# A change to a kernel

A Trainium2 kernel in raw Bass. Each change is traced through the code before it is run; then its result is given, and at the end why.

## The inputs

From the reference program:

~~~python
kernel_name = 'mk_xattn_ffn_d1_seqx_r4_6728f7'
~~~

The reference program's inputs, by name, type and shape:

~~~text
x: float32 [4, 1024, 256]
ctx_1024: float32 [4, 64, 256]
L0_xattn_Wq: float32 [256, 256]
L0_xattn_bq: float32 [256]
L0_xattn_Wk: float32 [256, 256]
L0_xattn_bk: float32 [256]
L0_xattn_Wv: float32 [256, 256]
L0_xattn_bv: float32 [256]
L0_ffn_gate_w: float32 [256, 8]
L0_ffn_w1: float32 [8, 256, 1024]
L0_ffn_w2: float32 [8, 1024, 256]
~~~

## The kernel

This version passes the check below. Parts that the changes do not touch are left out, as marked.

~~~python
from contextlib import ExitStack
import concourse.bass as bass
from concourse import mybir
F32 = mybir.dt.float32
F32R = mybir.dt.float32r
F16 = mybir.dt.float16
I32 = mybir.dt.int32
I16 = mybir.dt.int16
ALU = mybir.AluOpType
ACT = mybir.ActivationFunctionType
AX = mybir.AxisListType
P = 128
# ... lines 13 to 17 left out
def build(nc, x, xT, ctxT_in, Wq, WkT, Wv, WvT, bv, small, w1, w2, out):
    B, T, C = x.shape
    S = ctxT_in.shape[1] // B
# ... lines 21 to 23 left out
    NC = B * TC
    KC = C // P
    HC = H // P
    GT = 4
    NG = NC // GT
    GB = TC // GT
    LB = CAP // P
    UB = 2
    NU = B // UB
    NL = UB * LB
    UT = NL * P
    ST = NU * HC
    SL = P // B
    NB = CAP // SL
    assert NB == NU * NL and SL == 32
# ... lines 39 to 41 left out
    HB = B // 2
# ... lines 43 to 49 left out
    assert UB == HB and NU == 2
    SF = P // HB
    assert CAP == SF * NL
# ... lines 53 to 58 left out
    with ExitStack() as stack:
        def sb(name, shape, dt):
            return stack.enter_context(nc.sbuf_tensor(name, shape, dt))
        def sem(name):
            return stack.enter_context(nc.semaphore(name))
        bank = [stack.enter_context(nc.psum_tensor(f"bank{i}", [P, 512], F32)) for i in range(4)]
        wide = stack.enter_context(nc.psum_tensor("wide", [P, 4, 512], F32))
        bank += [wide[:, i] for i in range(4)]
        identf = sb("identf", [P, P], F32)
        onesb = sb("onesb", [P, P], F16)
        before = sb("before", [P, P], F16)
# ... lines 70 to 102 left out
        w1raw = raw[:, 0:2].rearrange("p a k n -> p (a k n)").rearrange("p (k h) -> p k h", k=KC)
        w2raw = raw[:, 2:4].rearrange("p a k n -> p (a k n)").rearrange("p (j d) -> p j d", j=HC)
        assert KC * H == 2 * KC * GP and HC * C == 2 * KC * GP
        rs1 = sb("rs1", [P, NC], F32)
        ysb = [sb(f"ysb{g}", [P, NL, C], F32) for g in range(NU)]
        assert NL == GT
# ... lines 109 to 147 left out
        own_first = sb("own_first", [P, HB, NL], F32)
        base_first = sb("base_first", [P, 2], F32)
        tok_first = sb("tok_first", [P, 2, NL, HB], F32)
        slot_first = sb("slot_first", [P, SF, TC], I16)
        in_first = sb("in_first", [P, HB, NL, TC], F16)
        val_first = sb("val_first", [P, HB, NL, TC], F16)
        hot_first = sb("hot_first", [P, HB, SF, TC], F16)
        sidx = sb("sidx", [P, NB], I32)
        w1hi = sb("w1hi", [P, HC, KC, P], F32R)
        w1lo = sb("w1lo", [P, HC, KC, P], F32R)
        w2both = sb("w2both", [P, HC, 2, C], F32R)
        w2hi, w2lo = w2both[:, :, 0], w2both[:, :, 1]
        xg = [sb(f"xg{g}", [P, NL, CX], F32) for g in range(NU)]
        pcol = [sb(f"pcol{g}", [P, NL], F32) for g in range(NU)]
        xhi = [sb(f"xhi{g}", [P, KC, UT], F32R) for g in range(NU)]
        xlo = [sb(f"xlo{g}", [P, KC, UT], F32R) for g in range(NU)]
# ... lines 164 to 170 left out
        x_loaded = [sem(f"x_loaded{g}") for g in range(NG)]
        xT_loaded = [sem(f"xT_loaded{g}") for g in range(NG)]
# ... lines 173 to 204 left out
        rows_stored = [sem(f"rows_stored{h}") for h in range(2)]
        rows_added = sem("rows_added")
        settled = sem("settled")
        xn_stored = [sem(f"xn_stored{h}") for h in range(2)]
# ... lines 209 to 245 left out
        own_set = sem("own_set")
        own_ready = sem("own_ready")
        gidx_ready = sem("gidx_ready")
        sidx_ready = sem("sidx_ready")
        raw_loaded = sem("raw_loaded")
        w1_hi = sem("w1_hi")
        w2_hi = sem("w2_hi")
        w1_split = sem("w1_split")
        w2_split = sem("w2_split")
        gathered = [sem(f"gathered{g}") for g in range(NU)]
# ... lines 256 to 270 left out
        y_ready = sem("y_ready")
# ... lines 272 to 274 left out
        def keep_wait(eng, passed):
            eng.sem_inc(passed, 1)
# ... lines 277 to 280 left out
        def rows_of(g):
            return x_all[:].rearrange("p b c d -> p (b c) d")[:, bass.ts(g, GT), :]
# ... lines 283 to 286 left out
        def attended_bank(g, i):
            if g == NG - 2:
                return bank[i] if i < 3 else wide[:, 0]
            if g == NG - 1:
                return wide[:, i + 1] if i < 3 else bank[3]
            return wide[:, i]
        def score_bank(g):
            return bank[g % 2][:, 0:GT * SX].rearrange("p (i s) -> p i s", i=GT)
        def counts(h):
            return bank[3 * h][:, 0:1]
        def floors(h):
            return bank[1 + h][:, 0:HB * E]
        def bases(n):
            return bank[3][:, 0:n * 2 * B].rearrange("p (e m b) -> p e m b", e=n, m=2)
        def first_bases(h):
            return bank[4 - 2 * h][:, 0:2 * HB].rearrange("p (m b) -> p m b", m=2)
        def first_list(h):
            return bank[5 - 2 * h][:, 0:HB * NL]
# ... lines 305 to 308 left out
        def part(s, last):
            if last and s >= HC:
                n = UT // 2
                at = (s - HC) // HC * n
                return 1, s % HC, slice(at, at + n), n
            return s // HC, s % HC, slice(0, UT), UT
        def h_at(s, last):
            return 4 if last and s == steps_of(last) - 1 else s % 4
        def joined(g, last):
            return not (last and g == NU - 1)
        def y_tile(i):
            return bank[4 + i]
        def rows_done(g, e, i):
            return NL * (NU * e + g) + i + 1
        FIRST = NL // 2
        UF = FIRST * P
        def first_bank(k, rest):
            return bank[(4 if rest else 6) + k][:, 0:UF]
        def gathered_rows(g, e):
            return 16 * NL * (e + 1) - (16 * FIRST if g == 0 else 0)
        def is_first(e):
            return isinstance(e, int) and e == 0
        def next_step(e):
            return 11 if is_first(e) else 10
# ... lines 333 to 341 stand in the diff
            return x_all[:].rearrange("p b c d -> p (b c) d")[:, bass.ts(g, GT), 0:C]
        def extra_cols(g):
            return x_all[:].rearrange("p b c d -> p (b c) d")[:, bass.ts(g, GT), C:CX]
        def run_experts(eng, body):
            body(0, False)
            with eng.Fori(1, E - 1) as e:
                body(e, False)
            body(E - 1, True)
        block = stack.enter_context(nc.Block())
        @block.sync
        def _(sp):
            x_g = x.rearrange("b (p q c) d -> p b q c d", q=GB, c=GT)
            xT_g = xT.rearrange("(k p) b n -> p k b n", p=P)
            sp.dma_start(wkT[:], WkT.rearrange("(k p) d -> p k d", p=P)).then_inc(kv_loaded, 16)
            sp.dma_start(wq_sb[:], Wq.rearrange("(k p) d -> p k d", p=P)).then_inc(q_loaded, 16)
            def load_turned(g):
                sp.dma_start(raw[:, g % 4], xT_g[:, :, g // GB, g % GB * GP:(g % GB + 1) * GP]).then_inc(xT_loaded[g], 16)
            for g in range(NG):
                sp.dma_start(xcols(g), x_g[:, g // GB, g % GB]).then_inc(x_loaded[g], 16)
                if g == 1:
                    sp.dma_start(wv_sb[:], Wv.rearrange("(k p) d -> p k d", p=P)).then_inc(v_loaded, 16)
                    sp.dma_start(bv_ext[:, 0:C], bv.rearrange("(a d) -> a d", a=1)).then_inc(v_loaded, 16)
                    sp.dma_start(wvT[:, :, 0:C], WvT.rearrange("(k p) d -> p k d", p=P)).then_inc(v_loaded, 16)
                if g < 4:
# ... lines 366 to 370 left out
            def store_rows(g):
                sp.wait_ge(x1_ready, GT * (g + 1))
                sp.dma_start(out_g[:, g // GB, g % GB], xcols(g)).then_inc(rows_stored[g // (NG // 2)], 16)
            for g in range(4, NG):
# ... lines 375 to 379 left out
            for g in range(NG):
                if g == NG - 3:
                    sp.wait_ge(scored, NG)
                    sp.dma_start(w1raw[:], w1[0].rearrange("(k p) h -> p k h", p=P)).then_inc(raw_loaded, 16)
                    sp.dma_start(w2raw[:], w2[0].rearrange("(k p) d -> p k d", p=P)).then_inc(raw_loaded, 16)
                store_rows(g)
            for b in range(B):
                sp.wait_ge(xn2_ready, GB * (b + 1) + b // HB + 1)
                sp.dma_start(xn_v[:, b], x_all[:, b]).then_inc(xn_stored[b // HB], 16)
            def load_next(e, last):
                if not last:
                    sp.wait_ge(w2_split, HC * (e + 1))
                    if is_first(e):
                        sp.wait_ge(gathered[1], gathered_rows(1, e))
                    sp.dma_start(w1raw[:], w1_v[:, e + 1]).then_inc(raw_loaded, 16)
                    sp.dma_start(w2raw[:], w2_v[:, e + 1]).then_inc(raw_loaded, 16)
# ... lines 396 to 398 left out
            sp.wait_ge(rows_added, 16 * NU * NL * E)
        @block.gpsimd
        def _(pool):
# ... lines 402 to 429 left out
            for g in range(NG):
                pool.wait_ge(stats1, g + 1)
                s = columns_of(st1, g)
                pool.tensor_tensor(apart[:], s[:, :, 1], s[:, :, 4], ALU.subtract).then_inc(var1, 1)
# ... lines 434 to 451 left out
            def gather(g, first=0):
                keep_wait(pool, pool_passed)
                for i in range(NL):
                    at = bass.IndirectOffsetOnAxis(ap=gidx[:, g * NL + i:g * NL + i + 1], axis=0)
                    pool.indirect_dma_start(out=xg[g][:, i, :], out_offset=None, in_=xn_dram,
                                            in_offset=at).then_inc(first_gathered if i < first else gathered[g], 16)
            def scatter(g, e):
                for i in range(NL):
                    pool.wait_ge(y_ready, NL + rows_done(g, e, i))
                    keep_wait(pool, pool_passed)
                    at = bass.IndirectOffsetOnAxis(ap=sidx[:, g * NL + i:g * NL + i + 1], axis=0)
                    pool.indirect_dma_start(out=out_rows, out_offset=at, in_=ysb[g][:, i, :], in_offset=None,
                                            compute_op=ALU.add).then_inc(rows_added, 16)
            pool.memset(own[:], 0.0).then_inc(own_set, 1)
            pool.memset(own_first[:], 0.0).then_inc(own_set, 1)
            pool.wait_ge(own_set, 2)
            for b in range(B):
                at = slice(b * SL, (b + 1) * SL)
                pool.memset(own[at, b], 1.0).then_inc(own_set, 1)
                pool.memset(own_base[at, :], float(b * T)).then_inc(own_set, 1)
            pool.wait_ge(own_set, 2 + 2 * B)
            for b in range(HB):
                at = slice(b * SF, (b + 1) * SF)
# ... lines 475 to 484 stand in the diff
                    pool.wait_ge(xg_turned, 2 * NU * e + 4)
                    pool.wait_ge(pcol_ready, 2 * e + 2)
                    gather(0)
                pool.wait_ge(sidx_ready, e + 1)
                scatter(0, e)
                if not last:
                    gather(1)
                scatter(1, e)
# ... lines 493 to 501 stand in the diff
            act.dma_start(ctxT[:], ctxT_in.rearrange("(k p) s -> p k s", p=P)).then_inc(kv_loaded, 16)
            act.dma_start(small_sb[:], small).then_inc(small_loaded, 16)
            act.wait_ge(consts, N_CONST)
            act.activation(warm[:], neghalf[:, 0:1], ACT.Exp)
            def keys():
                act.wait_ge(small_loaded, 16)
                act.wait_ge(folded, 1)
                act.activation(kT[:, 0], bank[3][:, 0:256], ACT.Identity, bias=bk_sb[:, 0:1]).then_inc(kT0_ready, 1)
            def folded_keys():
                for k in range(KC):
                    act.wait_ge(folded, 4 + k)
                    act.activation(qk[:, k, :, 0:S], wide[:, k, 0:B * S].rearrange("p (b s) -> p b s", b=B),
                                   ACT.Copy, scale=float(CS)).then_inc(qk_ready, 1)
                act.wait_ge(folded, 6)
                act.activation(qk_bias[:].rearrange("p b s -> p (b s)"), wide[:, 3, 0:B * S], ACT.Copy).then_inc(qk_bias_ready, 1)
            def folded_values():
                act.wait_ge(folded, 7)
                act.activation(wvT[:, :, C:CX], wide[:, 2, 16:16 + KC * EX].rearrange("p (k s) -> p k s", k=KC),
                               ACT.Copy).then_inc(wvT_ready, 1)
                act.activation(bv_ext[:, C:CX], wide[0:1, 2, 64:64 + EX], ACT.Copy).then_inc(wvT_ready, 1)
            def values(q):
                src = (wide[:, 0], bank[2])[q]
                act.wait_ge(folded, 8 + q)
                act.activation(v_sb[:, 2 * q], src[0:S, 0:VX], ACT.Copy).then_inc(v_ready, 1)
                act.activation(v_odd[S:P, q], src[S:P, 0:VX], ACT.Copy).then_inc(v_ready, 1)
            def copy_turned(g):
                act.wait_ge(prb_turned, g + 1)
                wait_count(act, attended, g - 1)
                act.activation(prbT[g % 2][:], bank[3][0:S, :], ACT.Copy).then_inc(prbT_ready, 1)
# ... lines 531 to 551 left out
            for g in range(NG - 2):
# ... lines 553 to 563 left out
            copy_turned(NG - 1)
            for g in range(NG - 3, NG):
# ... lines 566 to 576 left out
            act.wait_ge(rows_stored[0], 16 * (NG // 2))
# ... lines 578 to 584 left out
            act.wait_ge(rows_stored[1], 16 * (NG // 2))
            act.wait_ge(nb2_ready, 2)
            keep_probabilities(1)
            with act.Fori(NG // 2, NG) as g:
                normalise(g)
            act.activation(warm[:], neghalf[:, 0:1], ACT.Gelu)
            def w1_part(j, n):
                act.activation(w1hi[:, j], w1raw[:, :, bass.ts(j, P)], ACT.Copy).then_inc(w1_hi, 1)
            def w2_part(j, n):
                act.activation(w2hi[:, j], w2raw[:, j], ACT.Copy).then_inc(w2_hi, 1)
# ... lines 595 to 599 left out
            def x_part(g, k, n, src=2):
                act.wait_ge(xg_turned, n)
                act.activation(xhi[g][:, k], bank[src][:], ACT.Copy).then_inc(x_hi, 1)
            def gelu(s, n, last):
# ... lines 604 to 607 left out
                act.activation(hraw[s % 2][:, 0:width], bank[s % 2][:, 0:width], ACT.Gelu).then_inc(gelu_done, 1)
            def y_rows(g, e, last, lo, hi):
                if lo == 0:
                    act.wait_ge(pcol_ready, 2 * e + g + 1)
                if g == 0:
                    act.wait_ge(settled, e + 1)
                for i in range(lo, hi):
# ... lines 615 to 618 left out
                    else:
                        act.activation(ysb[g][:, i, :], y_tile(i)[:, 0:C], ACT.Copy,
                                       scale=pcol[g][:, i:i + 1]).then_inc(y_ready, 1)
# ... lines 622 to 629 left out
            def expert(e, last):
                for s in range(steps_of(last)):
                    if s in (turn_step(e), turn_step(e) + 1):
                        k = s - turn_step(e)
                        x_part(1, k, 2 * NU * e + 3 + k)
                    if s in (next_step(e), next_step(e) + 1) and not last:
                        x_part(0, s - next_step(e), 2 * NU * (e + 1) + s - next_step(e) + 1)
# ... lines 637 to 645 left out
                    if s > HC and not last:
                        j = s - HC - 1
                        act.wait_ge(ff2_done, (HC - 1) * (NU * e + 1) + j + 1)
# ... lines 649 to 651 left out
                    if s % HC == HC - 1:
                        if last and s >= HC:
                            half_of = (s - HC) // HC
                            y_rows(1, e, last, half_of * NL // 2, (half_of + 1) * NL // 2)
                        else:
                            y_rows(s // HC, e, last, 0, NL)
            run_experts(act, expert)
        @block.tensor
        def _(pe):
# ... lines 661 to 663 left out
            for _ in range(34):
                pe.matmul(bank[2][:, 0:P], onesb[:], onesb[:], start=True, stop=True)
            pe.wait_ge(kv_loaded, 32)
            for m in range(KC):
                for k in range(KC):
                    t = pe.matmul((bank[3][:, 0:256], wide[:, 3, 0:256])[m], wkT[:, k, m * P:(m + 1) * P], ctxT[:, k, :],
# ... lines 670 to 699 left out
            def values(q):
                dst = (wide[:, 0], bank[2])[q]
# ... lines 702 to 704 left out
            def keep_warm(dst, n):
                for _ in range(n):
                    turn(dst[:, 0:P], identf[:])
# ... lines 708 to 716 left out
            def turn_prb(g):
# ... lines 718 to 720 left out
                for i in range(GT):
                    t = turn(bank[3][0:S, i * P:(i + 1) * P], prb[g % 2][:, i, :])
                t.then_inc(prb_turned, 1)
            def attend(g):
                pe.wait_ge(prbT_ready, g + 1)
                if g == NG - 2:
                    pe.wait_ge(score_ready, NG)
                    pe.wait_ge(extra_ready, NG)
                elif g == NG - 1:
                    pe.wait_ge(x1_ready, GT * (NG - 2))
                    pe.wait_ge(prbT_ready, NG)
                else:
                    wait_count(pe, x1_ready, GT * g)
                for i in range(GT):
                    if g == NG - 2 and i == 3:
# ... lines 736 to 738 left out
                    if g >= NG - 2 and i == GT // 2 - 1:
# ... lines 740 to 750 left out
            for g in range(NG):
                if g + 2 < NG:
                    scores(g + 2)
                if g + 1 < NG:
# ... lines 755 to 757 left out
                elif g < NG - 2:
# ... lines 759 to 783 left out
            def second_half(n):
                count(1, 0, n)
                count(1, 1, n)
                raise_floor(1, n)
# ... lines 788 to 798 left out
            def rank_first(h):
                pe.wait_ge(first_summed, h + 1)
                sums = upto_first[:, h, :, :, TC - 1]
                o = first_bases(h)
                pe.matmul(o, before[:], sums, start=True, stop=False, skip_group_check=True)
                pe.matmul(o[:, 1], onesb[:], sums[:, 0], start=False, stop=True,
                          skip_group_check=True).then_inc(first_ranked, 1)
            def list_first(h):
                pe.wait_ge(first_tok_ready, h + 1)
                for c in range(TC):
                    if c % HT == 0:
                        pe.wait_ge(first_onehot, 2 * h + 1 + c // HT)
                    t = pe.matmul(first_list(h), hot_first[:, :, :, c].rearrange("p b s -> p (b s)"),
                                  val_first[:, :, :, c].rearrange("p b l -> p (b l)"), start=(c == 0), stop=(c == TC - 1))
                t.then_inc(first_listed, 1)
            for n in range(3):
                first_half(n)
            both_counted(3, 0)
            both_raised(4, 0)
            count(1, 0, 1)
            count(1, 1, 1)
            both_raised(5, 1)
            both_counted(6, 2)
            both_raised(7, 2)
            both_counted(8, 3)
            both_raised(9, 3)
            count(1, 0, 4)
            rank_first(0)
            count(1, 1, 4)
            raise_floor(1, 4)
# ... lines 829 to 835 stand in the diff
                o = bases(E - 1)
                pe.matmul(o, before[:], sums, start=True, stop=False, skip_group_check=True)
                pe.matmul(o[:, :, 1], onesb[:], sums[:, :, 0], start=False, stop=True,
                          skip_group_check=True).then_inc(ranked, 1)
            def list_expert(e):
                pe.wait_ge(tok_ready, e)
                pe.wait_ge(onehot_ready, e)
                for c in range(TC):
                    t = pe.matmul(bank[3][:, 0:B * NB], onehot[:, :, :, c].rearrange("p b s -> p (b s)"),
                                  tok_val[:, :, :, c].rearrange("p b l -> p (b l)"),
                                  start=(c == 0), stop=(c == TC - 1))
                t.then_inc(listed, 1)
            def turn_rows(g, k, n, src=None):
                if src is None:
                    pe.wait_ge(x_split, n)
                for i in range(NL):
                    t = turn(bank[src or 2][:, i * P:(i + 1) * P], xg[g][:, i, k * P:(k + 1) * P])
                t.then_inc(xg_turned, 1)
            def ff1(s, n, e, last=False):
                g, j, cols, width = part(s, last)
                if j == 0:
                    pe.wait_ge(x_hi, 2 * NU * e + 2 * (g + 1))
                if g == 0:
                    pe.wait_ge(w1_split, HC * e + j + 1)
# ... lines 860 to 862 left out
                for w, xx in ((w1hi, xhi), (w1lo, xhi), (w1hi, xlo)):
                    if j == 0 and xx is xlo:
                        pe.wait_ge(x_split, 2 * NU * e + 2 * (g + 1))
                    for k in range(KC):
                        t = pe.matmul(bank[s % 2][:, 0:width], w[:, j, k, :], xx[g][:, k, cols], start=(m == 0), stop=(m == 5))
                        m += 1
                t.then_inc(ff1_done, 1)
            def ff2_tile(s, i, e, last):
# ... lines 871 to 873 left out
                if j == 0:
                    pe.wait_ge(y_ready, rows_done(g, e, i))
                if not joined(g, last):
                    for m, (hh, w) in enumerate(((hhi, w2hi), (hhi, w2lo), (hlo, w2hi))):
# ... lines 878 to 883 left out
                def by_lo():
                    return pe.matmul(y[:, 0:C], hlo[h_at(s, last)][:, at], w2hi[:, j, :], start=False, stop=False,
# ... lines 886 to 891 left out
            def ff2(s, n, e, last):
                g, j, cols, width = part(s, last)
                if g == 0:
                    pe.wait_ge(w2_split, HC * e + j + 1)
                pe.wait_ge(h_split, n + 1)
                for i in range(cols.start // P, cols.stop // P):
                    t = ff2_tile(s, i, e, last)
                    if j == HC - 1:
                        t.then_inc(tile_done, 1)
                if j < HC - 1:
                    t.then_inc(ff2_done, 1)
            def first_turn(k, rest):
                for i in range(FIRST):
                    t = turn(first_bank(k, rest)[:, i * P:(i + 1) * P],
                             xg[0][:, i + (FIRST if rest else 0), k * P:(k + 1) * P])
                t.then_inc(xg_turned if rest else first_turned, 1)
            def first_cols(rest):
                return slice(UF, UT) if rest else slice(0, UF)
            def first_high(s, rest):
                cols = first_cols(rest)
                pe.wait_ge(w1_split, s + 1)
                for w in (w1hi, w1lo):
                    for k in range(KC):
                        pe.matmul(bank[s][:, cols], w[:, s, k, :], xhi[0][:, k, cols], start=(w is w1hi and k == 0), stop=False)
            def first_low(s, rest):
                cols = first_cols(rest)
                for k in range(KC):
                    pe.wait_ge(x_split if rest else first_split, k + 1)
                    t = pe.matmul(bank[s][:, cols], w1hi[:, s, k, :], xlo[0][:, k, cols], start=False, stop=(k == KC - 1))
                return t
# ... lines 922 to 944 stand in the diff
                for s in (b, c, z):
                    ff1(s, ST * e + s, e, True)
                for s in (o, a, b, c):
                    pe.wait_ge(h_split, ST * e + s + 1)
                    ff2_tile(s, NL - 2, e, True)
                ff2_tile(o, NL - 1, e, True)
                pe.wait_ge(h_split, ST * e + z + 1)
                ff2_tile(z, NL - 2, e, True).then_inc(tile_done, 1)
                for s in (a, b, c, z):
                    t = ff2_tile(s, NL - 1, e, True)
                t.then_inc(tile_done, 1)
            def expert(e, last):
                steps = steps_of(last)
                for s in range(steps):
# ... lines 959 to 979 stand in the diff
                        turn_rows(0, s - next_step(e), 2 * NU * (e + 1) + s - next_step(e))
                    if s == list_step(e) and not last:
                        list_expert(e + 1)
                    ff2(s, ST * e + s, e, last)
            run_experts(pe, expert)
        @block.vector
        def _(dve):
            dve.wait_ge(consts, N_CONST)
            dve.tensor_reduce(same_pair[0:NQ], identf[0:NQ, 0:NQ].rearrange("p (k n) -> p n k", k=KT), AX.X,
                              ALU.add).then_inc(pair_ready, 1)
            dve.wait_ge(pair_ready, 1)
            for r in range(ROUNDS):
                dve.tensor_scalar(raise_by[0:NQ, r], same_pair[0:NQ], float(2 ** (BITS - RB * (r + 1))), None,
                                  ALU.mult).then_inc(raise_ready, 1)
            dve.wait_ge(q_loaded, 16)
            dve.tensor_reduce(wq_mean[:], wq_sb[:], AX.X, ALU.add).then_inc(wq_summed, 1)
            dve.wait_ge(wq_summed, 1)
            dve.tensor_scalar(wq_mean[:], wq_mean[:], 1.0 / C, None, ALU.mult).then_inc(wq_summed, 1)
            dve.wait_ge(wq_summed, 2)
            for k in range(KC):
                dve.tensor_scalar(wq_sb[:, k], wq_sb[:, k], wq_mean[:, k:k + 1], None, ALU.subtract).then_inc(wq_ready, 1)
            dve.wait_ge(small_loaded, 16)
            dve.wait_ge(folded, 2)
            dve.tensor_scalar(kT[:, 1], wide[:, 3, 0:256], bk_sb[:, 1:2], None, ALU.add).then_inc(kT1_ready, 1)
            dve.wait_ge(folded, 3)
            for k in range(KC):
                dve.tensor_tensor(qk[:, k, :, S:S + E], gate_sb[:, k].unsqueeze(1).to_broadcast([P, B, E]),
                                  wide[:, 2, 0:E].unsqueeze(1).to_broadcast([P, B, E]),
                                  ALU.subtract).then_inc(gate_ready, 1)
# ... lines 1009 to 1039 left out
            def add_late(g):
                n, late = GT // 2, g - (NG - 2)
                dve.wait_ge(extra_ready, g + 1)
                dve.wait_ge(x1_ready, GT * g)
                for h in range(2):
# ... lines 1045 to 1047 left out
                    for i in range(h * n, (h + 1) * n):
                        dve.wait_ge(rinv_ready, NG - 2 + GT * late + i + 1)
# ... lines 1050 to 1053 left out
            def under_max(lo, hi, n):
                dve.wait_ge(soft, 3 * n + 1)
                dve.tensor_tensor(logits[:, lo:hi], gate_cols(lo, hi), gmax[:, lo:hi].unsqueeze(2).to_broadcast([P, hi - lo, E]),
                                  ALU.subtract).then_inc(soft, 1)
# ... lines 1058 to 1084 left out
            for g in range(NG - 2):
                scale_scores(g + 2)
                row_max(g + 2)
                if g + 4 < NG:
                    tile_stats(g + 4)
                if g == NG - 3:
# ... lines 1091 to 1097 left out
            add_late(NG - 2)
            add_late(NG - 1)
# ... lines 1100 to 1127 left out
            def w1_rest(j, n):
                dve.wait_ge(w1_hi, n + 1)
                dve.tensor_tensor(w1lo[:, j], w1raw[:, :, bass.ts(j, P)], w1hi[:, j].bitcast(F32),
                                  ALU.subtract).then_inc(w1_split, 1)
# ... lines 1132 to 1141 left out
            def above(h):
                dve.wait_ge(floor_taken[h], 1)
                dve.tensor_tensor(pairs(above_found[:, h]), pairs(upper[:, h]),
                                  half(found, h).rearrange("p b e -> p (b e)").unsqueeze(1).to_broadcast([P, TC, HB * E]),
                                  ALU.subtract).then_inc(above_ready[h], 1)
# ... lines 1147 to 1203 left out
            def token_rows(h):
                full = [P, HB, NL, TC]
                dve.wait_ge(first_blocks, 2 * (h + 1))
                dve.tensor_tensor(in_first[:], block_no[:, 0:NL].unsqueeze(1).to_broadcast(full),
# ... lines 1208 to 1210 left out
                dve.tensor_tensor(val_first[:], in_first[:], tok_no[:, 0:NL].unsqueeze(1).to_broadcast(full),
                                  ALU.mult).then_inc(first_tok_ready, 1)
                hot_rows(h, 1)
            def own_rows(h):
                dve.wait_ge(first_listed, h + 1)
                dve.scalar_tensor_tensor(out=tok_first[:, h].rearrange("p i b -> p b i"),
                                         in0=first_list(h).rearrange("p (b i) -> p b i", i=NL), scalar=base_first[:, h:h + 1],
                                         in1=own_first[:], op0=ALU.add, op1=ALU.mult).then_inc(first_own, 1)
            def index_rows(h):
                dve.wait_ge(first_own, h + 1)
                dve.tensor_reduce(gidx[:, h * NL:(h + 1) * NL], tok_first[:, h], AX.X, ALU.max).then_inc(gidx_ready, 1)
            def token_values(e):
                full = [P, B, NB, TC]
                dve.tensor_tensor(in_block[:], block_no[:].unsqueeze(1).to_broadcast(full),
                                  block_of[:, bass.ds(e, 1)].rearrange("p e b c -> p (e b) c").unsqueeze(2).to_broadcast(full),
# ... lines 1226 to 1230 left out
            def one_hot(e):
                full = [P, B, SL, TC]
                dve.tensor_tensor(onehot[:], slot_no[:].unsqueeze(1).to_broadcast(full),
                                  slot_of[:, bass.ds(e, 1)].rearrange("p e b c -> p (e b) c").unsqueeze(2).to_broadcast(full),
                                  ALU.is_equal).then_inc(onehot_ready, 1)
            def index_list(e):
                dve.wait_ge(listed, e)
                dve.scalar_tensor_tensor(out=own_tok[:].rearrange("p l b -> p b l"),
                                         in0=bank[3][:, 0:B * NB].rearrange("p (b l) -> p b l", b=B), scalar=own_base[:, 0:1],
                                         in1=own[:], op0=ALU.add, op1=ALU.mult).then_inc(own_ready, 1)
                dve.wait_ge(own_ready, e)
                dve.tensor_reduce(gidx[:], own_tok[:], AX.X, ALU.max).then_inc(gidx_ready, 1)
            def x_rest_part(g, k, n, src=2):
                dve.wait_ge(x_hi, n)
                dve.tensor_tensor(xlo[g][:, k], bank[src][:], xhi[g][:, k].bitcast(F32), ALU.subtract).then_inc(x_split, 1)
            def prob_column(g, e):
                dve.tensor_copy(pcol[g][:].unsqueeze(2), xg[g][:, :, C:C + E][:, :, bass.ds(e, 1)]).then_inc(pcol_ready, 1)
            def split_h(s, n, last=False):
                width = part(s, last)[3]
                dve.wait_ge(gelu_done, n + 1)
                dve.tensor_copy(hhi[h_at(s, last)][:, 0:width], hraw[s % 2][:, 0:width]).then_inc(h_hi, 1)
                dve.wait_ge(h_hi, n + 1)
                dve.tensor_tensor(hlo[h_at(s, last)][:, 0:width], hraw[s % 2][:, 0:width],
                                  hhi[h_at(s, last)][:, 0:width].bitcast(F32), ALU.subtract).then_inc(h_split, 1)
            def w2_rest(j, n):
                dve.wait_ge(w2_hi, n + 1)
                dve.tensor_tensor(w2lo[:, j], w2raw[:, j], w2hi[:, j].bitcast(F32),
                                  ALU.subtract).then_inc(w2_split, 1)
            def add_halves(g, e):
                for i in range(NL):
                    dve.wait_ge(y_low, rows_done(g, e, i))
                    dve.scalar_tensor_tensor(out=ysb[g][:, i, :], in0=y_tile(i)[:, 0:C], scalar=pcol[g][:, i:i + 1],
                                             in1=ysb[g][:, i, :], op0=ALU.mult, op1=ALU.add).then_inc(y_ready, 1)
# ... lines 1264 to 1324 left out
            first_half(9)
            keep_reached(1, 3)
            keep_reached(0, 9)
            candidates(1, 4)
            take_floor(0, 2 * ROUNDS, last_bits)
            whole_floor(0)
            mask_rows(0)
            compare(1, 0, 4)
            sum_rows(0)
            compare(1, 1, 4)
            place_rows(0)
            place_masked(0)
            slot_rows(0)
            keep_reached(1, 4)
            block_rows(0)
            token_rows(0)
            take_floor(1, ROUNDS, found)
            above(1)
            with_lower(1)
            dve.wait_ge(own_set, 2 + 2 * B + 3 * HB)
            own_rows(0)
            second_key(1)
            index_rows(0)
            shift_found(1)
# ... lines 1349 to 1369 stand in the diff
            def first_rest(k, rest):
                cols = slice(UF, UT) if rest else slice(0, UF)
                dve.wait_ge(x_hi if rest else first_hi, k + 1)
                dve.tensor_tensor(xlo[0][:, k, cols], first_bank(k, rest), xhi[0][:, k, cols].bitcast(F32),
                                  ALU.subtract).then_inc(x_split if rest else first_split, 1)
# ... lines 1375 to 1394 stand in the diff
            block_rows(1)
            token_rows(1)
            def mark_rest():
                for m, op in ((0, ALU.is_gt), (1, ALU.is_equal)):
# ... lines 1399 to 1404 stand in the diff
                                       mask[:, 1:E].rearrange("p e m b c -> p (e m b c)"), 0.0, ALU.mult, ALU.add).then_inc(summed, 1)
            def place_rest():
                def flat(ap):
                    return ap[:, 1:E].rearrange("p e m b c -> p (e m b c)")
                def rows(ap):
                    return ap[:, 1:E].rearrange("p e m b c -> p (e m b) c")
                def slots(ap):
                    return ap[:, 1:E].rearrange("p e b c -> p e (b c)")
                dve.wait_ge(summed, 1)
                dve.wait_ge(ranked, 1)
                dve.tensor_tensor(rows(place), rows(upto),
                                  bases(E - 1).rearrange("p e m b -> p (e m b)").unsqueeze(2).to_broadcast(
                                      [P, (E - 1) * 2 * B, TC]), ALU.add).then_inc(placed, 1)
                dve.wait_ge(placed, 1)
                dve.tensor_tensor(flat(place), flat(place), flat(mask), ALU.mult).then_inc(placed, 1)
                dve.wait_ge(placed, 2)
                pl = place[:, 1:E].rearrange("p e m b c -> p e m (b c)")
                dve.scalar_tensor_tensor(out=slots(slot_any), in0=pl[:, :, 0], scalar=-1.0, in1=pl[:, :, 1],
                                         op0=ALU.add, op1=ALU.add).then_inc(placed, 1)
                dve.wait_ge(placed, 3)
# ... lines 1425 to 1445 stand in the diff
                    if s == 3 and is_first(e):
                        place_rest()
                        dve.wait_ge(block_ready, 2)
# ... lines 1449 to 1455 stand in the diff
                        token_values(e + 1)
                    if s == list_step(e) - 2 and not last:
                        one_hot(e + 1)
                        token_numbers(e + 1)
                    if s == 4:
                        dve.wait_ge(settled, e + 1)
                        dve.tensor_copy(sidx[:], gidx[:]).then_inc(sidx_ready, 1)
                    if s == index_step(e) and not last:
                        dve.wait_ge(sidx_ready, e + 1)
                        index_list(e + 1)
                    if s in (next_step(e), next_step(e) + 1) and not last:
                        x_rest_part(0, s - next_step(e), 2 * NU * (e + 1) + s - next_step(e) + 1)
                    if s == 11 and not last:
                        dve.wait_ge(y_ready, NL + rows_done(0, e, NL - 1))
                    if HC - 1 <= s < 2 * HC - 1 and not last:
                        j = s - (HC - 1)
                        w1_rest(j, HC * (e + 1) + j)
                    if s > HC and not last:
                        j = s - HC - 1
                        w2_rest(j, HC * (e + 1) + j)
                    if s + 2 < steps_of(last) or not last:
                        split_h(s + 2, ST * e + s + 2, last)
                    if s % HC == HC - 1 and s < ST and joined(s // HC, last):
                        add_halves(s // HC, e)
            run_experts(dve, expert)
def layout(inputs):
# ... lines 1482 to 1486 left out
    B, T, C = x.shape
    KC, TC = C // P, T // P
# ... lines 1489 to 1510 left out
    for name, data in layout(inputs):
# ... lines 1512 to 1518 left out
~~~

## The check

Each version is built for the chip and then run in the instruction-level simulator with its race detector on. The run must end, and the outputs must be finite and agree with the reference within bounds. A version can fail by a data race, a semaphore race, a deadlock, NaN or inf, wrong values, a read of memory that it has not written, or a refusal by the build. The simulator fills memory that was never written with NaN and refuses most reads of bytes that still belong to an earlier tile.

## Change 1, to the kernel above

~~~diff
--- before.py
+++ after.py
@@ -333,9 +333,9 @@
         def list_step(e):
             return 6 if is_first(e) else 3
         def index_step(e):
-            return 8 if is_first(e) else 6
+            return 7 if is_first(e) else 6
         def turn_step(e):
-            return 4 if is_first(e) else 1
+            return 5 if is_first(e) else 1
         def columns_of(ap, g):
             return ap[:, bass.ts(g, GT)]
         def xcols(g):
@@ -475,10 +475,23 @@
                 pool.memset(own_first[at, b], 1.0).then_inc(own_set, 1)
                 for h in range(2):
                     pool.memset(base_first[at, h:h + 1], float((h * HB + b) * T)).then_inc(own_set, 1)
-            for g in range(NU):
-                pool.wait_ge(xn_stored[g], 16 * HB)
-                pool.wait_ge(gidx_ready, g + 1)
-                gather(g, FIRST if g == 0 else 0)
+            for h in range(2):
+                pool.wait_ge(rows_stored[h], 16 * (NG // 2))
+            pool.sem_inc(settled, 1)
+            pool.wait_ge(own_set, 2 + 2 * B + 3 * HB)
+            for j in range(HC):
+                pool.wait_ge(w1_hi, j + 1)
+                pool.tensor_tensor(w1lo[:, j], w1raw[:, :, bass.ts(j, P)], w1hi[:, j].bitcast(F32),
+                                   ALU.subtract).then_inc(w1_split, 1)
+            pool.wait_ge(xn_stored[0], 16 * HB)
+            pool.wait_ge(gidx_ready, 1)
+            gather(0, FIRST)
+            for j in range(HC):
+                pool.wait_ge(w2_hi, j + 1)
+                pool.tensor_tensor(w2lo[:, j], w2raw[:, j], w2hi[:, j].bitcast(F32), ALU.subtract).then_inc(w2_split, 1)
+            pool.wait_ge(xn_stored[1], 16 * HB)
+            pool.wait_ge(gidx_ready, 2)
+            gather(1)
             def expert(e, last):
                 if not last:
                     pool.wait_ge(gidx_ready, e + 3)
@@ -493,9 +506,6 @@
                 if not last:
                     pool.wait_ge(rows_added, 16 * NU * NL * (e + 1))
                     pool.sem_inc(settled, 1)
-            for h in range(2):
-                pool.wait_ge(rows_stored[h], 16 * (NG // 2))
-            pool.sem_inc(settled, 1)
             run_experts(pool, expert)
         @block.scalar
         def _(act):
@@ -829,7 +839,8 @@
             list_first(0)
             for n in range(5, 8):
                 second_half(n)
-                keep_warm(bank[4], 3)
+                if n < 7:
+                    keep_warm(bank[4], 3)
             def rank_rest():
                 pe.wait_ge(summed, 1)
                 sums = upto[:, 1:E, :, :, TC - 1]
@@ -922,23 +933,24 @@
             pe.wait_ge(first_gathered, 16 * FIRST)
             for k in range(KC):
                 first_turn(k, False)
+            keep_warm(bank[4], 4)
             pe.wait_ge(first_hi, KC)
             first_high(0, False)
             first_high(1, False)
             count(1, 0, 8)
             count(1, 1, 8)
+            pe.wait_ge(gathered[0], gathered_rows(0, 0))
+            for k in range(KC):
+                first_turn(k, True)
             first_low(0, False)
             first_low(1, False)
             raise_floor(1, 8)
-            pe.wait_ge(gathered[0], gathered_rows(0, 0))
-            for k in range(KC):
-                first_turn(k, True)
-            second_half(9)
             pe.wait_ge(x_hi, KC)
             first_high(0, True)
             first_high(1, True)
             first_low(0, True).then_inc(ff1_done, 1)
             first_low(1, True).then_inc(ff1_done, 1)
+            second_half(9)
             TAIL = 5
             def last_rows(e, steps):
                 o, a, b, c, z = range(steps - TAIL, steps)
@@ -959,21 +971,28 @@
                     if last and s == steps - TAIL:
                         last_rows(e, steps)
                         break
+                    turned_late = is_first(e) and s == turn_step(e) + 1
+                    if s == 1 and is_first(e):
+                        rank_first(1)
+                    if s == 2 and is_first(e):
+                        list_first(1)
+                    if s == 4 and is_first(e):
+                        rank_rest()
+                    if turned_late:
+                        turn_rows(1, 1, 3)
+                        list_expert(1)
+                        ff2(s, s, e, last)
                     if s + 2 < steps:
                         ff1(s + 2, ST * e + s + 2, e, last)
                     elif not last:
                         ff1(s + 2 - ST, ST * e + s + 2, e + 1)
+                    if turned_late:
+                        continue
                     if s == turn_step(e):
                         pe.wait_ge(gathered[1], gathered_rows(1, e))
                     if s in (turn_step(e), turn_step(e) + 1):
                         k = s - turn_step(e)
                         turn_rows(1, k, 2 * NU * e + 2 + k)
-                    if s == 0 and is_first(e):
-                        rank_first(1)
-                    if s == 1 and is_first(e):
-                        list_first(1)
-                    if s == 3 and is_first(e):
-                        rank_rest()
                     if s == next_step(e) and not last:
                         pe.wait_ge(gathered[0], gathered_rows(0, e + 1))
                     if s in (next_step(e), next_step(e) + 1) and not last:
@@ -1349,21 +1368,15 @@
             dve.wait_ge(key_ready[1], 2)
             compare(1, 0, 5)
             compare(1, 1, 5)
-            w1_rest(0, 0)
             keep_reached(1, 5)
-            w1_rest(1, 1)
             candidates(1, 6)
             compare(1, 0, 6)
             compare(1, 1, 6)
-            w1_rest(2, 2)
             keep_reached(1, 6)
-            w1_rest(3, 3)
             candidates(1, 7)
             compare(1, 0, 7)
             compare(1, 1, 7)
-            w1_rest(4, 4)
             keep_reached(1, 7)
-            w1_rest(5, 5)
             candidates(1, 8)
             compare(1, 0, 8)
             compare(1, 1, 8)
@@ -1375,20 +1388,19 @@
             first_rest(0, False)
             first_rest(1, False)
             keep_reached(1, 8)
-            w1_rest(6, 6)
+            first_rest(0, True)
+            first_rest(1, True)
+            dve.sem_inc(y_ready, NL)
             candidates(1, 9)
             compare(1, 0, 9)
             compare(1, 1, 9)
-            w1_rest(7, 7)
             keep_reached(1, 9)
-            first_rest(0, True)
-            first_rest(1, True)
+            split_h(0, 0)
             take_floor(1, 2 * ROUNDS, last_bits)
             whole_floor(1)
             mask_rows(1)
             sum_rows(1)
-            w2_rest(0, 0)
-            split_h(0, 0)
+            split_h(1, 1)
             place_rows(1)
             place_masked(1)
             slot_rows(1)
@@ -1399,6 +1411,7 @@
                     dve.tensor_tensor(mask[:, 1:E, m], prob[:].rearrange("p b c e -> p e b c")[:, 1:E],
                                       found[:].bitcast(F32).rearrange("p b e -> p e b")[:, 1:E].unsqueeze(3).to_broadcast(
                                           [P, E - 1, B, TC]), op).then_inc(masks, 1)
+            def sum_rest():
                 dve.wait_ge(masks, 2)
                 dve.tensor_tensor_scan(upto[:, 1:E].rearrange("p e m b c -> p (e m b c)"),
                                        go_on[:].rearrange("p e m b c -> p (e m b c)"),
@@ -1425,21 +1438,16 @@
                 dve.tensor_scalar(slots(block_of), slots(slot_any), SL.bit_length() - 1, None,
                                   ALU.logical_shift_right).then_inc(block_ready, 1)
                 dve.tensor_scalar(slots(slot_of), slots(slot_any), SL - 1, None, ALU.bitwise_and).then_inc(block_ready, 1)
-            dve.sem_inc(y_ready, NL)
-            for j in range(1, 4):
-                w2_rest(j, j)
-            split_h(1, 1)
-            w2_rest(4, 4)
-            own_rows(1)
-            w2_rest(5, 5)
-            index_rows(1)
-            w2_rest(6, 6)
             def expert(e, last):
                 for s in range(steps_of(last)):
-                    if s == 0:
+                    if s == 0 and not is_first(e):
                         w2_rest(HC - 1, HC * e + HC - 1)
                     if s == 1 and is_first(e):
+                        own_rows(1)
+                        index_rows(1)
                         mark_rest()
+                    if s == 2 and is_first(e):
+                        sum_rest()
                     if s in (turn_step(e), turn_step(e) + 1):
                         k = s - turn_step(e)
                         x_rest_part(1, k, 2 * NU * e + 3 + k)
@@ -1449,7 +1457,7 @@
                     if s == 3:
                         dve.wait_ge(gathered[0], gathered_rows(0, e))
                         prob_column(0, e)
-                    if s == 5:
+                    if s == 5 and not is_first(e) or s == 6 and is_first(e):
                         dve.wait_ge(gathered[1], gathered_rows(1, e))
                         prob_column(1, e)
                     if s == list_step(e) - 3 and not last:
~~~

### Trace

**Step 1. The hunks in order.**
- Index helpers: for e=0 `index_step` goes 8→7 and `turn_step` 4→5. `list_step` stays 6.
- Pool: waits on `rows_stored` and `sem_inc(settled)` move up. Pool takes the first expert's `w1lo` and `w2lo` subtractions (`w1_split`, `w2_split`), with `gather(0)` and `gather(1)` between and after them.
- PE before the loop: one `keep_warm(bank[4])` dropped, one added. `first_turn(k, True)` (banks 4, 5) moves before `first_low(.., False)`, and `second_half(9)` (banks 2, 3) moves last.
- PE loop, e=0: `rank_first(1)`, `list_first(1)`, `rank_rest` move to s=1, 2, 4. At s=6 the order is turn, list, ff2, ff1, then `continue`.
- DVE before the loop: the `w1_rest` and `w2_rest` calls go, and `first_rest(.., True)`, `sem_inc(y_ready)`, `split_h(0)` and `split_h(1)` move up.
- DVE loop: `own_rows(1)`, `index_rows(1)` at s=1, `sum_rest` at s=2, `prob_column(1)` at s=6 for e=0.

**Step 2. Pool operands.** `pool.tensor_tensor(w1lo[:, j], w1raw.., w1hi[:, j].bitcast(F32))` has SBUF operands only, so the GpSimd bar on PSUM is met. `w1hi[:, j]` is written by ACT, which increments `w1_hi`, and Pool waits `j + 1`. The raw bytes were read by that same ACT instruction, so their load is ordered before it. The output is F32R as on DVE; the Trainium skill does not say GpSimd differs. `w2lo` is the second plane of `w2both`, disjoint from the plane ACT writes.

**Step 3. Who still counts `w1_split` and `w2_split`?** The Pool loops give 8 and 8 (HC=8, as NU·HC=16 steps fits steps 10, 11 and the range `HC-1..2*HC-2`). The seven removed `w2_rest` calls (0; 1..3; 4; 5; 6) plus the s=0 call, skipped by `not is_first(e)`, make 8. The eight `w1_rest` calls are all gone. No duplicate, no gap. For a Fori variable `is_first` is false, so w2 part 7 of later experts still comes at s=0.

**Step 4. Can Pool and DVE increments mix?** DVE's first one is `w1_rest(0, 8)` at s=7, waiting `w1_hi >= 9`. That needs the next raw load, for which SP waits `w2_split >= 8`, all from Pool. Each Q7 core runs its instructions in order, and completion joins all eight, so the eighth w2 completion implies the w1 reads finished. The reload of `raw` and the DVE increments are both ordered.

**Step 5. Does Pool wait on something behind itself?** `gather(0)` now follows `w1_hi >= 8`. If ACT placed a w1 part after the first x part, it would wait for `first_turned`, hence for `gather(0)`: a cycle. ACT's pre-loop order is left out, so this cannot be closed from printed lines. A w1 part needs only raw data, which argues for its being early. `gather(1)` follows `w2_hi >= 8`; even if part 7 is at ACT's s=0, nothing there needs gather(1) before s=5. `rows_stored` depends on SP stores, which precede `xn_stored`. Own memsets are covered by the count 2+2B+3HB: 2, 2B, then 3 per HB trip.

**Step 6. PE/DVE handshake before the loop.** PE: high False, count 8, wait full gather, `first_turn(True)`, low False, `raise_floor(1,8)`, `x_hi`, high and low True, `second_half(9)`. DVE: `first_rest(False)`, `keep_reached(1,8)`, `first_rest(True)`, `candidates(1,9)`, compares, `keep_reached(1,9)`. `first_rest(True)` needs ACT's x_hi, from turns that no longer wait on low False. Low True needs `x_split` 1 and 2, given before DVE waits for round 9. No cycle.

**Step 7. PSUM there.** In bank 0, high False starts columns 0:256 and low False ends them before high True starts 256:512 and clears the bank's bits. The data of the finished half stays. Banks 4 and 5 held `first_bases(0)` and `first_list(0)`; their DVE readers come before `gidx_ready` 1, which precedes the gather PE awaited. The added `keep_warm(bank[4], 4)` follows `first_gathered`, with the same ordering, and is followed by PE's own turn into bank 4.

**Step 8. Is the early `sem_inc(y_ready, NL)` a false release?** It is a sequencer increment immediately after `first_rest(1, True)`, so it can fire while bank 5 is still being read. The first writer is `ff2(0)`. Before it PE runs `first_low(.., True)`, waiting `x_split` 2, which is attached to that read. Banks 6 and 7 are covered by `first_split`, and ACT's reads by `x_hi`. The read is closed by `pe.wait_ge(x_split if rest else first_split, k + 1)`.

**Step 9. Loop e=0, s=0..4.** PE s=0 needs h_split 1 and w2_split 1: `split_h(0,0)` precedes, and Pool reaches w2 without gidx 2. DVE `place_rows(1)` needs rank_first(1), at PE's s=1 start. PE s=1 ff2 needs h_split 2, given by `split_h(1,1)` before `place_rows(1)`. DVE s=1 `own_rows(1)` needs first_listed 2, at PE's s=2 start; PE's wait there is token_rows(1), earlier on DVE. DVE s=2 sums, and DVE s=3 `place_rest` waits for ranked, at PE's s=4 start. PE s=3 needs h_split 4, from DVE s=1. PE s=4 needs h_split 5, from DVE s=2. All move forward.

**Step 10. Banks 2 and 3.** `rank_first(1)` overwrites floors in bank 2 after first_summed 2, behind `take_floor` on DVE. `list_first(1)` in bank 3 follows its token wait, behind `keep_reached(1,9)`. `rank_rest` waits `summed`, after `own_rows(1)` read bank 3. `list_expert(1)` waits tok_ready and onehot_ready, which follow `place_rest` at DVE s=3 and s=4.

**Step 11. s=5, 6, 7.** PE s=5: ff1(7), gathered[1], `turn_rows(1,0,2)`, ff2(5). DVE s=5 gives x_split 3. PE s=6: `turn_rows(1, 1, 3)` matches 2+k with k=1; list, ff2(6), ff1(8) needing x_hi 4 and x_split 4, supplied by ACT and DVE at their s=6 from xg_turned 4. `continue` skips only branches already done or for other steps, so ff2_done is counted once. `split_h(8)` reuses `hhi[0]` after ff2(4), which precedes ff1(8).
DVE copies `sidx` at s=4, waits gathered[1] at s=6, and rewrites `gidx` at s=7, after both gathers and `listed` 1. Pool's wait for gidx_ready 3 follows.

**Step 12. Masks and settled.** `sum_rest` keeps `wait_ge(masks, 2)`. `settled` reaches 1 after both row stores, still before any scatter. ACT's `y_rows` and DVE's s=4 wait for the same value.

**Step 13. Weighing.** No printed line gives a fault. The riskiest access is `ff2(0)` into bank 5 after the early y_ready, closed by the x_split wait. What stays open is ACT's hidden part order in Step 5 and any aliasing of `hhi`. The forecast is a pass.

Verdict before the run: it passes the check (chance of passing: 83 in 100).

### Result

The version passed the check. It also gave the right result on a Trainium2 chip.

## Why change 1 passed

A near version failed with a data race:

~~~text
RaceCondition: Serialization hazard (Pool instruction with Q7 core 0 writing SBUF partitions 64-79 then Pool instruction with Q7 core 4 writing SBUF partitions 64-79): the earlier instruction is Pool instruction #103 and engine Pool is only synchronized with Pool instructions through #97 when the current instruction issues; two Q7 cores both reading, or both writing, the same 16 SBUF partitions at the same time can corrupt data and hang the Pool engine (seen on trn2 hardware). Make the Pool engine wait for the earlier instruction's completion before it issues the current one.
Earlier instruction:
[cut]
~~~

From that version to this one:

~~~diff
--- before.py
+++ after.py
@@ -479,4 +479,5 @@
                 pool.wait_ge(rows_stored[h], 16 * (NG // 2))
             pool.sem_inc(settled, 1)
+            pool.wait_ge(own_set, 2 + 2 * B + 3 * HB)
             for j in range(HC):
                 pool.wait_ge(w1_hi, j + 1)
~~~

The change gives Pool its first printed compute work after the `own_first` and `base_first` memsets: `pool.tensor_tensor(w1lo[:, j], ...)` on all 128 partitions. B = 128/32 = 4, so HB = 2 and SF = 64. For b = 1 the three memsets start at partition 64. Q7 cores are counted from the operand's start, so core 0 writes partitions 64-79 there, while in the subtraction core 4 writes them. The skill's GPSIMD page says consecutive Pool instructions are no barrier between cores.

`pool.wait_ge(own_set, 2 + 2 * B + 3 * HB)`, which is 16, makes Pool wait for every memset first. The near version lacks only this line, and its message names exactly core 0, then core 4, writing partitions 64-79. Six memsets follow the wait for `2 + 2 * B`, matching synchronization through #97 and an earlier instruction #103, likely the last `base_first` memset. The message cuts off before naming the pair; the later one is likely the first `w1lo` subtraction.

Before the change, the printed Pool code after these memsets issued only waits, semaphore increments and indirect DMAs, so no other core wrote those partitions. The message supplies the deciding rule.

The trace in hindsight. The forecast was right. However, the trace never reached the real risk. Step 5 says "Own memsets are covered by the count 2+2B+3HB", which is the right sum (16), but checks it only as a wait that can be met and never asks what it protects. Step 2 checks operand memory and not which core writes which partitions. Step 4 rests on each core keeping its own order, which holds between the full-partition subtractions but does not cover memsets starting at 64. Step 13 ranks `ff2(0)` into bank 5 as riskiest; its closing wait is sound. Step 5 leaves ACT's order to unseen lines, and Step 13 leaves `hhi` aliasing open; the pass shows no deadlock or reported race from either.

To carry over. When a change adds a Pool compute instruction after Pool instructions on a partition slice, count the Q7 cores from each operand's start partition; where different cores touch the same 16 partitions, look for a Pool wait on the earlier instruction's completion.
